# A change to a kernel

A Trainium2 kernel in raw Bass. Each change is traced through the code before it is run; then its result is given, and at the end why.

## The inputs

From the reference program:

~~~python
kernel_name = 'mk_audio_tower_d1_tok_audfeat512_r4_7a560d'
~~~

The reference program's inputs, by name, type and shape:

~~~text
x: float32 [8, 750, 128]
L0_tok_W: float32 [128, 640]
L0_tok_b: float32 [128]
L0_tok_gamma: float32 [128]
L0_tok_beta: float32 [128]
L0_attn_Wq: float32 [128, 128]
L0_attn_bq: float32 [128]
L0_attn_Wk: float32 [128, 128]
L0_attn_bk: float32 [128]
L0_ffn_pos_w: float32 [128, 1, 3]
L0_ffn_pos_b: float32 [128]
L0_ffn_qkv_w: float32 [384, 128]
L0_ffn_qkv_b: float32 [384]
L0_ffn_wo_w: float32 [128, 128]
L0_ffn_wo_b: float32 [128]
~~~

## The kernel

This version passes the check below. Parts that the changes do not touch are left out, as marked.

~~~python
from collections import namedtuple
from contextlib import ExitStack
import concourse.bass as bass
from concourse import mybir
P = 128
F32 = mybir.dt.float32
BF16 = mybir.dt.bfloat16
ALU = mybir.AluOpType
ACT = mybir.ActivationFunctionType
AX = mybir.AxisListType
STEPS = 48
AHEAD = 8
# ... lines 13 to 20 left out
PLACES = {(1, "F"): "h_rows0", (1, "G"): "h_rows1", (6, "F"): "xn_cols0", (7, "F"): "xn_cols1",
# ... lines 22 to 29 left out
END = {(27, "F"): "o_rows0", (31, "F"): "o_rows1", (43, "F"): "o_rows2", (55, "F"): "o_rows3"}
AFTER = {(33, "F"): "o_cols0", (37, "G"): "o_cols1", (44, "F"): "out0", (44, "G"): "out1"}
LAST_END = {(52, "F"): "o_rows3", (54, "F"): "o_cols0", (54, "G"): "o_cols1", (56, "F"): "out0", (56, "G"): "out1"}
GROUP = 4
LANE = 32
VALUES_AT = 52
WARM_MID = {4: 2, 8: 1, 12: 2, 16: 2, 20: 2, 24: 2, 28: 2, 42: 2}
# ... lines 37 to 42 stand in the diff
         "S0.2": "q1", "conv0": "y_cols0", "conv1": "y_cols0", "conv2": "y_cols1",
         "conv3": "y_cols1", "qh0": "conv1", "kh0": "conv1", "qh1": "conv3", "kh1": "conv3", "v0": "conv2",
         "v1": "conv3", "out0": "o_cols0", "out1": "o_cols1"} | {f"A0.{_t}": f"P1.{_t}" for _t in range(6)}
assert all(FIRST <= j < LAST_PERIOD and ((j + AHEAD) % STEPS, slot) not in PLACES for j, slot in list(END) + list(AFTER))
Job = namedtuple("Job", "name batch number bank after")
# ... lines 48 to 59 stand in the diff
            front = b + 1 + (j + AHEAD) // STEPS
            out.append((b, j, front if front < batches else None))
    return out
def timetable(periods):
    jobs, number, held, beside, last = {}, {}, {}, None, periods[-1][0]
    for b, j, front in periods:
        for at in (j, j + 1):
            for slot in "FG":
                if front is not None and (place(at), slot) in PLACES:
                    name, batch = PLACES[place(at), slot], front
                elif (at, slot) == (j, "F") and ending(b, j, front, last + 1) is not None:
                    name, batch = "v1", ending(b, j, front, last + 1)
                elif b >= 0 and (at, slot) in END and not (b == last and END[at, slot] in LAST_END.values()):
                    name, batch = END[at, slot], b
                elif b > 0 and (at, slot) in AFTER:
                    name, batch = AFTER[at, slot], b - 1
                elif b == last and (at, slot) in LAST_END:
                    name, batch = LAST_END[at, slot], b
# ... lines 78 to 84 stand in the diff
                    bank, beside = "beside F", (n, at)
                else:
                    if bank == "F" and beside is not None:
                        after += [beside[0]] if at > beside[1] + 1 else []
                        beside = None
                    held[bank] = n
# ... lines 91 to 93 left out
def audio_tower_kernel(nc: bass.Bass, x, tok_W, tok_b, tok_gamma, tok_beta, attn_Wq, attn_bq, attn_Wk, attn_bk,
                       pos_w, pos_b, qkv_w, qkv_b, wo_w, wo_b, out):
    B, T, C = x.shape
    TAPS = tok_W.shape[1] // C
    N = T - TAPS + 1
    H2 = N // 2
    NT = -(-N // P)
    NP = NT * P
    LAST = N - (NT - 1) * P
    XR = T // NT
    HEADS = 8
    D = C // HEADS
    DA = D + 1
    SCALE = float(C) ** -0.5
    EPS = 1e-5
    WEIGHT_LOADS = 14
    TPB = HEADS * NT
# ... lines 111 to 115 left out
    RQ = len(PAIRS) * D
    qk_parts = nc.dram_tensor("qk_parts", [B, 2, 3, C, NP], BF16, kind="Internal").ap()
    QUARTERS = ((0, H2 // 2 + 1), (H2 // 2 + 1, H2 // 2), (H2, H2 // 2 + 1), (H2 + H2 // 2 + 1, H2 // 2))
    PERIODS = calendar(B)
    JOBS, NUMBER = timetable(PERIODS)
    with ExitStack() as ctx:
        def sb(name, shape, dt=F32):
            return ctx.enter_context(nc.sbuf_tensor(name, shape, dt))
        def sem(name):
            return ctx.enter_context(nc.semaphore(name))
        pair = [ctx.enter_context(nc.psum_tensor(f"pair{i}", [P, 2, 512], F32)) for i in range(4)]
# ... lines 127 to 130 left out
        W_cols = sb("W_cols", [P, TAPS, P])
        Wq_sb = sb("Wq_sb", [P, P])
        Wk_sb = sb("Wk_sb", [P, P])
        qkv_rows = sb("qkv_rows", [P, 3, P])
        qkv_cols = sb("qkv_cols", [P, 3, P])
        wo_rows = sb("wo_rows", [P, P])
        wo_cols = sb("wo_cols", [P, P])
        vec = sb("vec", [P, 6])
        qkvb = sb("qkvb", [P, 2, 1])
        posw = sb("posw", [P, 3])
        vb_row = sb("vb_row", [P, C])
        wob_row = sb("wob_row", [P, C])
        bq_s = sb("bq_s", [P, 1])
        q2b_s = sb("q2b_s", [P, 1])
        posw1 = sb("posw1", [P, 1])
        taps = sb("taps", [P, 3, P])
        real = sb("real", [P, NT])
        neg_half = sb("neg_half", [P, NT])
        x_sb = sb("x_sb", [P, 2, NT, P])
        xT = sb("xT", [P, 2, T])
        hT = sb("hT", [P, B, NP])
# ... lines 152 to 155 left out
        bn_scale = sb("bn_scale", [P, 1])
        bn_tmp = sb("bn_tmp", [P, 1])
        bn_bias = sb("bn_bias", [P, 1])
        hb = sb("hb", [P, NP])
        h1 = sb("h1", [P, NT, P])
        h2 = sb("h2", [P, NT, P])
        ln_stats = sb("ln_stats", [P, NT, 6])
        ln_mv = sb("ln_mv", [P, NT, 2])
        ln_ve = sb("ln_ve", [P, NT])
        ln_pow = sb("ln_pow", [P, NT])
        ln_rstd = sb("ln_rstd", [P, NT])
        xn = sb("xn", [P, NT, P])
        xnT = sb("xnT", [P, NP])
        qT = sb("qT", [P, NP])
        kT = sb("kT", [P, N])
        att_sc = sb("att_sc", [P, N])
        neg_max = sb("neg_max", [P, 1])
        prob = sb("prob", [P, NP])
        row_sum = sb("row_sum", [P, 1])
        row_inv = sb("row_inv", [P, 2])
        probT = sb("probT", [P, NT, P])
        att = sb("att", [P, P])
        yn = sb("yn", [P, NT, P])
        yT = sb("yT", [P, NP + 1])
        y2T = sb("y2T", [P, NP])
        qf = sb("qf", [P, 2, N])
        rem = sb("rem", [P, 2, N])
        parts = sb("parts", [P, 2, 3, NP], BF16)
        v_rows = sb("v_rows", [P, NT, P])
# ... lines 185 to 193 left out
        o_raw = sb("o_raw", [P, HEADS, NT, DA])
        o_inv = sb("o_inv", [P, TPB])
        o_n = sb("o_n", [P, NT, HEADS, D])
        oT = sb("oT", [P, NP])
        proj = sb("proj", [P, NT, P])
        res = sb("res", [P, NT, P])
# ... lines 200 to 212 left out
        s_conv = sem("conv_products")
        s_h = sem("h_in_sbuf")
        s_bst = sem("batch_stats")
# ... lines 216 to 221 stand in the diff
        s_lst = sem("ln_stats_done")
        s_lmv = sem("ln_mv_done")
        s_lve = sem("ln_var_eps")
        s_lpow = sem("ln_power")
        s_lrs = sem("ln_rstd_done")
        s_xn = sem("xn_ready")
        s_yn = sem("yn_ready")
        s_nmax = sem("attn_max")
        s_prob = sem("attn_probs")
        s_rinv = sem("attn_inverse")
        s_h2 = sem("h2_tiles")
        s_resid = sem("residual_with_bias")
        s_p1 = sem("qk_part1")
        s_rem = sem("qk_remainder")
        s_p2 = sem("qk_part2")
        s_p3 = sem("qk_part3")
# ... lines 238 to 257 left out
        s_oinv = sem("o_inverse")
        s_on = sem("o_normalised")
        s_res = sem("result_ready")
        s_out = sem("result_stored")
        def halves(ap):
            return ap.rearrange("p (h n) -> p h n", h=2)
# ... lines 264 to 269 left out
        def copied(eng, name, batch):
            eng.wait_ge(s_drain, NUMBER[name, batch] + 1)
        def periods(eng_period):
            before = None
            for b, j, front in PERIODS:
                eng_period(b, j, front, before)
                before = b, j, front
        def steps(b, j, lag):
            i = j - lag
            n = b * TPB + i
            return (i, n) if 0 <= n < B * TPB and (b >= 0) else (None, None)
# ... lines 281 to 289 stand in the diff
            return (g, number) if b >= 0 and j % GROUP == 2 and 0 <= number < B * GROUPS else (None, None)
        def apart(ins):
            return ins.wait_op(s_id0, 2, "sem-ge")
        block = ctx.enter_context(nc.Block())
        @block.sync
        def _(sp):
            sp.dma_start(W_rows[:], tok_W.rearrange("o (c f) -> o c f", c=TAPS)).then_inc(s_w_tok, 16)
            for u in range(2):
                sp.dma_start(x_sb[0:XR, u], x[u].rearrange("(t p) f -> p t f", p=XR)).then_inc(s_xin[u], 16)
            sp.dma_start(vec[:, 0:1], tok_b.rearrange("(p a) -> p a", a=1)).then_inc(s_w_bias, 16)
# ... lines 300 to 306 left out
            ):
                sp.dma_start(dst, src).then_inc(s_w, 16)
            for j in range(2):
                sp.dma_start(qkvb[:, j, :], qkv_b[C * j:C * (j + 1)].rearrange("(p a) -> p a", a=1)).then_inc(s_w, 16)
            for i, v in enumerate((tok_gamma, tok_beta, attn_bq, attn_bk, pos_b)):
                sp.dma_start(vec[:, i + 1:i + 2], v.rearrange("(p a) -> p a", a=1)).then_inc(s_w, 16)
            with sp.Fori(1, B // 2) as p:
                for u in range(2):
                    sp.wait_ge(s_xps, 2 * p + u - 1)
# ... lines 316 to 324 stand in the diff
                if not (b == 0 and h < 2):
                    sp.wait_ge(s_st, b * TPB + NT * (h - 1))
                c = D * (h % HEADS)
                def wait_stored(w, part):
                    if h % HEADS == 0:
                        sem, each = stored(w, part)
                        sp.wait_ge(sem, each * (fb + 1))
                        sp.sem_inc(s_seen, 1)
                wait_stored(0, 0)
                for i, (row, times) in enumerate(((0, 3), (3, 2), (5, 1))):
                    sp.dma_start(stack[D * row:D * (row + times), u, 0, :],
                                 qk_parts[fb, 0, i:i + 1, c:c + D, :].broadcast_to([times, D, NP])
                                 ).then_inc(s_stack[u], 16)
                wait_stored(1, 0)
                for row, count in ((5, 1), (3, 2), (0, 3)):
                    if row == 0:
# ... lines 341 to 346 stand in the diff
                             ).then_inc(s_out, 16)
                sp.dma_start(out[b, (NT - 1) * P:N, :], res[0:LAST, NT - 1, :]).then_inc(s_out, 16)
            def batch(b):
                for h in range(3, HEADS):
                    load_stack(b, h)
                if b < B - 1:
# ... lines 353 to 357 left out
                if b < B - 1:
                    load_stack(b, HEADS + 2)
            sp.sem_inc(s_out, 16)
            store_parts(0)
            load_stack(0, 0)
            load_stack(0, 1)
# ... lines 364 to 371 stand in the diff
        @block.gpsimd
        def _(pool):
            nc.gpsimd.memset(ident[:], 0.0).then_inc(s_id0, 1)
# ... lines 375 to 412 left out
            def front_ops(p, fb):
# ... lines 414 to 432 left out
                if p in A_AT:
                    t = A_AT.index(p)
                    copied(pool, f"A0.{t}", fb)
                    nc.gpsimd.tensor_tensor(h2[:, t, :], att[:], h1[:, t, :], ALU.add).then_inc(s_h2, 1)
                if p == RESID_AT:
                    pool.wait_ge(s_h2, NT * fb + NT)
                    nc.gpsimd.tensor_tensor(hT[:, fb, :].rearrange("p (t c) -> p t c", t=NT), h2[:],
                                            wob_row[:].unsqueeze(1).broadcast_to([P, NT, P]), ALU.add
                                            ).then_inc(s_resid, 1)
                for w, name, at in ((0, "qh1", QK_AT), (1, "kh1", QK_AT + 2)):
                    if p == at:
# ... lines 444 to 459 stand in the diff
                                            [P, NT, HEADS, D]), ALU.add).then_inc(s_v, 1)
            def result(b):
                copied(pool, "out1", b)
                pool.wait_ge(s_out, 32 * b + 16)
                for f in range(2):
                    nc.gpsimd.tensor_tensor(res[:, 3 * f:3 * f + 3, :].rearrange("p t c -> p (t c)"),
                                            proj[:, 3 * f:3 * f + 3, :].rearrange("p t c -> p (t c)"),
                                            hT[:, b, 3 * P * f:3 * P * (f + 1)], ALU.add).then_inc(s_res, 1)
            def period(b, j, front, before):
# ... lines 469 to 473 left out
                if i is not None:
# ... lines 475 to 478 left out
                    apart(nc.gpsimd.tensor_copy(shift[:, :, RQ:RQ + 1], top_a[:, :, 0:1])).then_inc(s_shift1, 1)
                    pool.wait_ge(s_shift1, twos + 1)
                    nc.gpsimd.tensor_tensor(shift[:, :, RQ + 1:RQ + 2], top_a[:, :, 0:1], shift[:, :, RQ:RQ + 1],
                                            ALU.subtract).then_inc(s_shift, 1)
                if ending(b, j, front, B) is not None:
                    last_parts(1, ending(b, j, front, B))
                if front is not None and place(j) == QK_AT + 2:
# ... lines 486 to 500 stand in the diff
            def mm(o, l, r, start=True, stop=True):
                return nc.tensor.matmul(o, lhsT=l, rhs=r, start=start, stop=stop, skip_group_check=True)
            pe.wait_ge(s_w_tok, 16)
            pe.wait_ge(s_id, 3)
            for c in range(TAPS):
                last = nc.tensor.transpose(pair[0][:, c // 3, P * (c % 3):P * (c % 3 + 1)], W_rows[:, c, :], ident[:])
            last.then_inc(s_wt, 1)
# ... lines 508 to 540 left out
            def turn(bank, blocks, src):
                for n, t in enumerate(blocks):
                    last = nc.tensor.transpose(bank[:, P * n:P * (n + 1)], src(t), ident[:])
                return last
            HALF = (range(0, 3), range(3, NT))
            last_f = []
            def job(b, j, slot, front):
# ... lines 548 to 580 left out
                elif kind == "y_cols":
                    pe.wait_ge(s_yn, NT * fb + 3 * half + 3)
                    last = turn(bank, HALF[half], lambda t: yn[:, t, :])
                elif kind == "conv":
                    first, count = QUARTERS[half]
                    for k in range(3):
                        last = mm(bank[:, 0:count], taps[:, k, :], yT[:, first + k:first + k + count], k == 0, k == 2)
                elif kind in ("qh", "kh"):
                    last = mm(bank[:, 0:H2], qkv_cols[:, ("qh", "kh").index(kind), :], y2T[:, tokens])
                elif kind == "v":
                    for n, k in enumerate(HALF[half]):
                        last = mm(bank[:, P * n:P * (n + 1)], y2T[:, P * k:P * (k + 1)], qkv_cols[:, 2, :])
                elif kind == "o_rows":
# ... lines 594 to 620 stand in the diff
                    last = mm(pair[s][:, f, 0:H2], stack[0:RQ, u, 0, P * (i % NT):P * (i % NT + 1)],
                              stack[0:RQ, u, 1, H2 * f:H2 * (f + 1)])
                last.then_inc(s_sc, 1)
# ... lines 624 to 643 left out
            def products(g, number):
# ... lines 645 to 647 left out
                for k in range(NT):
                    for m in range(GROUP):
                        h = (GROUP * g + m) // NT % HEADS
                        last = mm(pair[3][LANE * m:LANE * (m + 1), 1, 3 * P:4 * P], v_aug[:, k, DA * h:DA * h + LANE],
                                  wT[:, g % 2, k, m, :], k == 0, k == NT - 1)
                last.then_inc(s_pv, 1)
            def period(b, j, front, before):
                i, n = steps(b, j, 0)
                masks, m = steps(b, j, 2)
                late = front is not None and place(j) in A_AT
                if i is not None:
                    scores(b, i, n)
                if masks is not None:
# ... lines 661 to 667 stand in the diff
                    masked(masks + 1, m + 1)
                if late:
                    job(b, j, "F", front)
                g, number = group_at(b, j)
                if g is not None:
                    earlier = JOBS.get((before[0], before[1] + 1, "G", before[2]))
                    if earlier is not None:
                        pe.wait_ge(s_drain, earlier.number + 1)
# ... lines 676 to 688 stand in the diff
            act.wait_ge(s_wt, 1)
            nc.scalar.activation(W_cols[:, 0:3, :], pair[0][:, 0, 0:3 * P], ACT.Copy).then_inc(s_wc, 1)
            nc.scalar.activation(W_cols[:, 3:TAPS, :], pair[0][:, 1, 0:(TAPS - 3) * P], ACT.Copy).then_inc(s_wc, 1)
            def tok(p, first):
                for u in range(2):
# ... lines 694 to 696 left out
                    nc.scalar.activation(halves(xT[:, u, :]), pair[u][:, :, 0:T // 2], ACT.Copy).then_inc(s_xT, 1)
                if first:
                    act.wait_ge(s_w_bias, 16)
                for u in range(2):
                    act.wait_ge(s_conv, 2 * p + u + 1)
                    nc.scalar.activation(halves(hT[:, 2 * p + u, 0:N]), pair[2 + u][:, :, 0:H2], ACT.Relu,
                                         bias=vec[:, 0:1]).then_inc(s_h, 1)
            tok(0, True)
            with act.Fori(1, B // 2) as p:
                tok(p, False)
            act.wait_ge(s_wt, 2)
            nc.scalar.activation(qkv_cols[:], pair[1][:, 0, 0:3 * P], ACT.Copy).then_inc(s_wc, 1)
            nc.scalar.activation(wo_cols[:], pair[1][:, 1, 0:P], ACT.Copy).then_inc(s_wc, 1)
            act.wait_ge(s_bn, 1)
# ... lines 711 to 720 stand in the diff
                half = int(name.split(".")[0][-1])
                t = int(name.split(".")[1]) if "." in name else None
                tokens = slice(H2 * half, H2 * (half + 1))
                tiles = slice(3 * half, 3 * half + 3)
                width = 3 * P
                at = width * half
# ... lines 727 to 805 left out
            def period(b, j, front, before):
# ... lines 807 to 826 left out
                if i is not None:
                    penalty(b, i, n)
                    act.wait_ge(s_row, n // 2 + 1)
                    nc.scalar.activation(
                        stack[RQ:RQ + 2, (i // NT) % 2, 0, P * (i % NT):P * (i % NT + 2)].rearrange("p (s q) -> p s q", s=2),
                        pair[2][RQ:RQ + 2, :, 3 * P:4 * P], ACT.Copy).then_inc(s_rowc, 1)
                if late:
# ... lines 834 to 839 stand in the diff
            nc.vector.memset(stack[RQ:RQ + 2, :, 1, :], -1.0).then_inc(s_ones, 1)
            with dve.Fori(0, B // 2) as p:
                for u in range(2):
                    dve.wait_ge(s_h, 2 * p + u + 1)
                    for f in range(2):
                        nc.vector.bn_stats(stats[:, 2 * p + u, f, :], hT[:, 2 * p + u, H2 * f:H2 * (f + 1)]
                                           ).then_inc(s_bst, 1)
            dve.wait_ge(s_bst, 2 * B)
# ... lines 848 to 858 left out
            def statistics(ln, tiles, fb):
                for t in tiles:
                    if ln == 0:
                        if t in (0, 3):
                            copied(dve, f"h_rows{t // 3}", fb)
                    else:
                        dve.wait_ge(s_h2, NT * fb + t + 1)
                    nc.vector.bn_stats(ln_stats[:, t, :], (h1, h2)[ln][:, t, :]).then_inc(s_lst, 1)
            def aggregates(ln, tiles, fb):
                for t in tiles:
                    dve.wait_ge(s_lst, NT * (2 * fb + ln) + t + 1)
                    apart(nc.vector.bn_aggr(ln_mv[:, t, :], ln_stats[:, t, :])).then_inc(s_lmv, 1)
# ... lines 871 to 892 left out
            def period(b, j, front, before):
# ... lines 894 to 906 left out
                def second_eight(s):
                    dve.wait_ge(s_rest, n + s + 1)
                    if n:
                        dve.wait_ge(s_pen, n + s - 1)
                    apart(nc.vector.max(top_b[:, s, :], rest[:, s, :])).then_inc(s_tb, 1)
                if i is not None:
# ... lines 913 to 921 stand in the diff
                    second_eight(0)
                    without_them(1)
                if front is not None:
# ... lines 925 to 931 stand in the diff
def kernel(**inputs):
    import numpy as _np
    import concourse.bacc as _bacc
# ... lines 935 to 949 left out
~~~

## The check

Each version is built for the chip and then run in the instruction-level simulator with its race detector on. The run must end, and the outputs must be finite and agree with the reference within bounds. A version can fail by a data race, a semaphore race, a deadlock, NaN or inf, wrong values, a read of memory that it has not written, or a refusal by the build. The simulator fills memory that was never written with NaN and refuses most reads of bytes that still belong to an earlier tile.

## Change 1, to the kernel above

~~~diff
--- before.py
+++ after.py
@@ -37,6 +37,8 @@
 WARM_ROWS = {0: 5, 4: 6, 8: 1, 32: 5, 36: 3, 40: 5, 44: 5}
 WARM_END = {4: 1, 8: 1, 12: 1, 16: 1, 20: 1, 24: 1, 26: 1, 42: 2}
 ALONE_MID = {4: 2, 6: 2, 8: 2, 10: 2, 12: 2, 14: 2, 16: 2, 18: 2, 20: 2, 22: 2, 24: 2, 26: 2, 28: 2, 30: 2, 32: 2, 34: 2, 36: 2, 38: 2, 40: 2, 42: 2}
+FILL_ROWS, FILL_COLS = 12, 5
+TAIL_MID, TAIL_ROWS, TAIL_END = {48: 4}, {}, {46: 3, 48: 4, 50: 2, 52: 6}
 ALONE_ROWS = {4: 3, 8: 3, 12: 3, 16: 3, 20: 3, 24: 3, 28: 3, 32: 3, 36: 3, 40: 3, 44: 3}
 ALONE_END = {2: 2, 4: 3, 8: 3, 10: 2, 12: 3, 14: 2, 16: 3, 18: 2, 20: 3, 22: 2, 24: 3, 28: 3, 32: 2, 34: 2, 36: 2, 38: 2, 40: 3}
 NEEDS = {"q0": "xn_cols0", "q1": "xn_cols1", "k0": "xn_cols0", "k1": "xn_cols1", "S0.0": "k0", "S1.0": "k1",
@@ -48,12 +50,11 @@
 def place(j):
     return (j + AHEAD) % STEPS
 def ending(b, j, front, batches):
-    if place(j) == 0 and (front or (b, j) == (batches - 2, STEPS - AHEAD)):
-        return front - 1 if front else batches - 1
+    if place(j) == 0 and (front is None and (b, j) == (batches - 2, STEPS - AHEAD) or front is not None and front > 1):
+        return batches - 1 if front is None else front - 1
     return None
 def calendar(batches):
-    out = [(-1, j, 0) for j in range(-AHEAD, STEPS - AHEAD, 2)]
-    out += [(-1, j, 1) for j in range(-AHEAD, 0, 2)]
+    out = [(-1, j, 1) for j in range(-AHEAD, 0, 2)]
     out += [(0, j, 1) for j in range(0, FIRST, 2)]
     for b in range(batches):
         for j in range(FIRST, LAST_PERIOD, 2):
@@ -78,7 +79,7 @@
                 else:
                     continue
                 n = len(jobs)
-                bank = n % 4 if batch == 0 and b < 0 else slot
+                bank = slot
                 after = [number[NEEDS[name], batch]] if name in NEEDS else []
                 after += [held[bank]] if bank in held else []
                 if bank == "F" and name.startswith("A0"):
@@ -216,6 +217,31 @@
         s_bagg = sem("bn_chain")
         s_bpow = sem("bn_rstd")
         s_bn = sem("bn_affine_ready")
+        s_f_rows = sem("first_h_rows")
+        s_f_h1 = sem("first_h1_in_sbuf")
+        s_f_cols = sem("first_xn_cols")
+        s_f_xT = sem("first_xnT_in_sbuf")
+        s_f_qk = sem("first_qk_products")
+        s_f_qkT = sem("first_qk_in_sbuf")
+        s_f_sc = sem("first_scores")
+        s_f_pcols = sem("first_prob_cols")
+        s_f_probT = sem("first_probT_in_sbuf")
+        s_f_att = sem("first_attention_output")
+        s_f_ycols = sem("first_yn_cols")
+        s_f_yT = sem("first_yT_in_sbuf")
+        s_f_conv = sem("first_conv_products")
+        s_f_y2T = sem("first_y2T_in_sbuf")
+        s_f_qk2 = sem("first_final_qk_products")
+        s_f_qf = sem("first_q_in_sbuf")
+        s_f_kf = sem("first_k_in_sbuf")
+        s_f_remq = sem("first_q_remainder")
+        s_f_remk = sem("first_k_remainder")
+        s_f_q2 = sem("first_q_part2")
+        s_f_k2 = sem("first_k_part2")
+        s_f_q3 = sem("first_q_part3")
+        s_f_k3 = sem("first_k_part3")
+        s_f_v = sem("first_v_products")
+        s_f_vrows = sem("first_v_in_sbuf")
         s_full = sem("job_done")
         s_drain = sem("job_copied_out")
         s_hb = sem("h_normalised")
@@ -281,9 +307,7 @@
         def job_bank(job):
             if job.bank == "beside F":
                 return pair[3][:, 0, 3 * P:4 * P]
-            if job.bank in ("F", "G"):
-                return pair[3][:, "FG".index(job.bank), :]
-            return pair[job.bank // 2][:, job.bank % 2, :]
+            return pair[3][:, "FG".index(job.bank), :]
         def group_at(b, j):
             g = (j - 2) // GROUP - 1
             number = b * GROUPS + g
@@ -316,9 +340,12 @@
                     sp.dma_start(x_sb[0:XR, u], x[2 * p + u].rearrange("(t p) f -> p t f", p=XR)
                                  ).then_inc(s_xin[u], 16)
             def store_parts(fb):
-                for part, ready, before in ((0, s_p1, 4 * fb + 2), (1, s_p2, 2 * fb), (2, s_p3, 2 * fb)):
+                for part, ready, before in ((0, s_p1, 4 * fb + 2), (1, s_p2, 2 * fb - 2), (2, s_p3, 2 * fb - 2)):
                     for w in range(2):
-                        sp.wait_ge(ready, before + w + 1)
+                        if fb or part == 0:
+                            sp.wait_ge(ready, before + w + 1)
+                        else:
+                            sp.wait_ge(((s_f_q2, s_f_k2), (s_f_q3, s_f_k3))[part - 1][w], 2)
                         sp.dma_start(qk_parts[fb, w, part], parts[:, w, part, :]).then_inc(stored(w, part)[0], 16)
             def load_stack(b, h):
                 u, fb = h % 2, b + h // HEADS
@@ -341,6 +368,14 @@
                         wait_stored(1, 2)
                     sp.dma_start(stack[D * row:D * (row + count), u, 1, :], qk_parts[fb, 1, 0:count, c:c + D, :]
                                  ).then_inc(s_stack[u], 16)
+            def store_last_result():
+                sp.wait_ge(s_res, 2 * B - 1)
+                sp.dma_start(out[B - 1, 0:3 * P, :].rearrange("(t p) c -> p t c", p=P), res[:, 0:3, :]
+                             ).then_inc(s_out, 16)
+                sp.wait_ge(s_res, 2 * B)
+                sp.dma_start(out[B - 1, 3 * P:(NT - 1) * P, :].rearrange("(t p) c -> p t c", p=P), res[:, 3:NT - 1, :]
+                             ).then_inc(s_out, 16)
+                sp.dma_start(out[B - 1, (NT - 1) * P:N, :], res[0:LAST, NT - 1, :]).then_inc(s_out, 16)
             def store_result(b):
                 sp.wait_ge(s_res, 2 * b + 2)
                 sp.dma_start(out[b, 0:(NT - 1) * P, :].rearrange("(t p) c -> p t c", p=P), res[:, 0:NT - 1, :]
@@ -364,8 +399,8 @@
             load_stack(0, 2)
             for b in range(B):
                 batch(b)
-            store_result(B - 1)
-            sp.wait_ge(s_out, 32 * B + 16)
+            store_last_result()
+            sp.wait_ge(s_out, 32 * B + 32)
             for w, part in ((0, 0), (1, 0), (1, 2)):
                 sem, each = stored(w, part)
                 sp.wait_ge(sem, each * B)
@@ -444,16 +479,52 @@
                         copied(pool, name, fb)
                         nc.gpsimd.tensor_tensor(rem[:, w, :], qf[:, w, :], parts[:, w, 0, 0:N], ALU.subtract
                                                 ).then_inc(s_rem, 1)
+            def first_deviations(ln, half):
+                done, some = 2 * ln + half + 1, slice(3 * half, 3 * half + 3)
+                pool.wait_ge(s_lmv, NT * ln + 3 * half + 3)
+                apart(nc.gpsimd.tensor_scalar(ln_ve[:, some], ln_mv[:, some, 1], EPS, None, ALU.add)
+                      ).then_inc(s_lve, 1)
+                pool.wait_ge(s_lve, done)
+                nc.gpsimd.tensor_tensor(ln_pow[:, some], ln_ve[:, some], neg_half[:, some], ALU.pow
+                                        ).then_inc(s_lpow, 1)
+                pool.wait_ge(s_lpow, done)
+                nc.gpsimd.tensor_tensor(ln_rstd[:, some], ln_pow[:, some], real[:, some], ALU.mult
+                                        ).then_inc(s_lrs, 1)
+            def first_q_parts(half):
+                tokens = slice(H2 * half, H2 * (half + 1))
+                pool.wait_ge(s_f_qf, half + 1)
+                nc.gpsimd.tensor_tensor(rem[:, 0, tokens], qf[:, 0, tokens], parts[:, 0, 0, tokens], ALU.subtract
+                                        ).then_inc(s_f_remq, 1)
+                pool.wait_ge(s_f_remq, half + 1)
+                nc.gpsimd.tensor_copy(parts[:, 0, 1, tokens], rem[:, 0, tokens]).then_inc(s_f_q2, 1)
+                pool.wait_ge(s_f_q2, half + 1)
+                nc.gpsimd.tensor_tensor(parts[:, 0, 2, tokens], rem[:, 0, tokens], parts[:, 0, 1, tokens], ALU.subtract
+                                        ).then_inc(s_f_q3, 1)
+            def first_residual():
+                pool.wait_ge(s_h2, NT)
+                nc.gpsimd.tensor_tensor(hT[:, 0, :].rearrange("p (t c) -> p t c", t=NT), h2[:],
+                                        wob_row[:].unsqueeze(1).broadcast_to([P, NT, P]), ALU.add
+                                        ).then_inc(s_resid, 1)
+            def first_front():
+                first_deviations(0, 0)
+                first_deviations(0, 1)
+                first_deviations(1, 0)
+                first_deviations(1, 1)
+                first_q_parts(0)
+                first_q_parts(1)
             def last_parts(w, fb):
-                pool.wait_ge(s_rem, 2 * fb + w + 1)
+                pool.wait_ge(s_rem, 2 * (fb - 1) + w + 1)
                 parts_free(pool, w, 1, fb)
                 nc.gpsimd.tensor_copy(parts[:, w, 1, 0:N], rem[:, w, :]).then_inc(s_p2, 1)
-                pool.wait_ge(s_p2, 2 * fb + w + 1)
+                pool.wait_ge(s_p2, 2 * (fb - 1) + w + 1)
                 parts_free(pool, w, 2, fb)
                 nc.gpsimd.tensor_tensor(parts[:, w, 2, 0:N], rem[:, w, :], parts[:, w, 1, 0:N], ALU.subtract
                                         ).then_inc(s_p3, 1)
             def values(fb):
-                copied(pool, "v1", fb)
+                if fb:
+                    copied(pool, "v1", fb)
+                else:
+                    pool.wait_ge(s_f_vrows, 2)
                 nc.gpsimd.tensor_tensor(v_aug[:, :, 0:HEADS * DA].rearrange("p t (h d) -> p t h d", d=DA)[:, :, :, 0:D],
                                         v_rows[:].rearrange("p t (h d) -> p t h d", d=D),
                                         vb_row[:].rearrange("p (h d) -> p h d", d=D).unsqueeze(1).broadcast_to(
@@ -486,15 +557,17 @@
                     last_parts(0, front)
                 if front is not None:
                     front_ops(place(j), front)
-                if b >= 0 and j == (54 if b == B - 1 else 56):
+                if b < 0 and j == -2:
+                    first_residual()
+                if b >= 0 and j == (48 if b == B - 1 else 56):
+                    heads = slice(0, 6 if b == B - 1 else HEADS)
                     pool.wait_ge(s_oinv, b + 1)
-                    nc.gpsimd.tensor_tensor(o_n[:].rearrange("p t h d -> p h t d"), o_raw[:, :, :, 0:D],
-                                            o_inv[:].rearrange("p (h t) -> p h t", t=NT).unsqueeze(3).broadcast_to(
-                                                [P, HEADS, NT, D]), ALU.mult).then_inc(s_on, 1)
+                    nc.gpsimd.tensor_tensor(o_n[:, :, heads, :].rearrange("p t h d -> p h t d"), o_raw[:, heads, :, 0:D],
+                                            o_inv[:].rearrange("p (h t) -> p h t", t=NT)[:, heads, :].unsqueeze(3
+                                            ).broadcast_to([P, heads.stop, NT, D]), ALU.mult).then_inc(s_on, 1)
                 if b > 0 and j == 46:
                     result(b - 1)
-                if b == B - 1 and j == 58:
-                    result(b)
+            first_front()
             periods(period)
         @block.tensor
         def _(pe):
@@ -594,27 +667,119 @@
                     pe.wait_ge(s_o, GROUPS * fb + 3 * half + 3)
                     last = turn(bank, range(3 * half, 3 * half + 3), lambda g: o_heads[:, g, :])
                 elif kind == "o_cols":
-                    pe.wait_ge(s_on, fb + 2)
+                    pe.wait_ge(s_on, fb + 2 + fb // (B - 1))
                     last = turn(bank, HALF[half], lambda t: o_n[:, t, :, :].rearrange("p h d -> p (h d)"))
                 elif kind == "out":
                     for n, k in enumerate(HALF[half]):
                         last = mm(bank[:, P * n:P * (n + 1)], oT[:, P * k:P * (k + 1)], wo_cols[:])
                 last.then_inc(s_full, 1)
-            def warm(b, j, front, with_front, alone):
-                if b < 0 or j >= TPB and b == B - 1:
+            def warm(b, j, front, with_front, alone, tail):
+                if b < 0:
                     return
-                count = (alone if front is None else with_front).get(j % TPB, 0)
+                if j >= TPB - 2 and b == B - 1:
+                    count = tail.get(j, 0)
+                else:
+                    count = (alone if front is None else with_front).get(j % TPB, 0)
                 if count:
                     pe.wait_ge(s_drain, last_f[-1] + 1)
                 for _ in range(count):
                     mm(pair[3][:, 0, 0:P], wo_cols[:], W_cols[:, 0, :])
+            def constants(count, bank):
+                for _ in range(count):
+                    mm(bank[:, 0:P], wo_cols[:], W_cols[:, 0, :])
+            def first_front():
+                a, c, e, g = pair
+                pe.wait_ge(s_hb, 1)
+                for half in range(2):
+                    turn(a[:, half, :], HALF[half], lambda t: hb[:, P * t:P * (t + 1)]).then_inc(s_f_rows, 1)
+                constants(FILL_ROWS, e[:, 0, :])
+                pe.wait_ge(s_xn, 3)
+                turn(c[:, 0, :], HALF[0], lambda t: xn[:, t, :]).then_inc(s_f_cols, 1)
+                constants(2, e[:, 0, :])
+                pe.wait_ge(s_f_xT, 1)
+                mm(e[:, 0, 0:H2], Wq_sb[:], xnT[:, 0:H2]).then_inc(s_f_qk, 1)
+                mm(e[:, 1, 0:H2], Wk_sb[:], xnT[:, 0:H2]).then_inc(s_f_qk, 1)
+                pe.wait_ge(s_xn, NT)
+                turn(c[:, 1, :], HALF[1], lambda t: xn[:, t, :]).then_inc(s_f_cols, 1)
+                pe.wait_ge(s_f_xT, 2)
+                mm(g[:, 0, 0:H2], Wk_sb[:], xnT[:, H2:N]).then_inc(s_f_qk, 1)
+                mm(g[:, 1, 0:H2], Wq_sb[:], xnT[:, H2:N]).then_inc(s_f_qk, 1)
+                pe.wait_ge(s_f_h1, 2)
+                def first_scores(t):
+                    if t >= 2:
+                        pe.wait_ge(s_prob, t - 1)
+                    for f in range(2):
+                        if t == 0:
+                            pe.wait_ge(s_f_qkT, 2 + f)
+                        if t == 2:
+                            pe.wait_ge(s_f_qkT, 4)
+                        last = mm(pair[t % 2][:, f, 0:H2], qT[:, P * t:P * (t + 1)], kT[:, H2 * f:H2 * (f + 1)])
+                    last.then_inc(s_f_sc, 1)
+                first_scores(0)
+                first_scores(1)
+                for t in range(NT):
+                    pe.wait_ge(s_prob, t + 1)
+                    for f in range(2):
+                        if t == 0:
+                            pe.wait_ge(s_f_qkT, 2)
+                        turn(e[:, f, :], HALF[f], lambda j: prob[:, P * j:P * (j + 1)]).then_inc(s_f_pcols, 1)
+                    if t < NT - 2:
+                        first_scores(t + 2)
+                    if t == 4:
+                        pe.wait_ge(s_yn, 3)
+                        turn(a[:, 0, :], HALF[0], lambda t: yn[:, t, :]).then_inc(s_f_ycols, 1)
+                    if t == 5:
+                        pe.wait_ge(s_f_yT, 1)
+                        first_conv(0)
+                        first_conv(1)
+                    pe.wait_ge(s_f_probT, 2 * t + 2)
+                    if t >= 2:
+                        pe.wait_ge(s_h2, t - 1)
+                    elif t == 0:
+                        pe.wait_ge(s_f_qkT, 4)
+                    for k in range(NT):
+                        last = mm(g[:, t % 2, 0:P], probT[:, k, :], xn[:, k, :], k == 0, k == NT - 1)
+                    last.then_inc(s_f_att, 1)
+                pe.wait_ge(s_f_y2T, 2)
+                first_qk(0)
+                constants(FILL_COLS, g[:, 0, :])
+                pe.wait_ge(s_yn, NT)
+                turn(a[:, 1, :], HALF[1], lambda t: yn[:, t, :]).then_inc(s_f_ycols, 1)
+                pe.wait_ge(s_f_yT, 2)
+                first_conv(2)
+                first_conv(3)
+                pe.wait_ge(s_f_y2T, 3)
+                pe.wait_ge(s_f_yT, 1)
+                first_values(0)
+                pe.wait_ge(s_f_y2T, 4)
+                pe.wait_ge(s_f_qf, 1)
+                pe.wait_ge(s_f_kf, 1)
+                first_qk(1)
+                first_values(1)
+            def first_conv(quarter):
+                first, count = QUARTERS[quarter]
+                if quarter >= 2:
+                    pe.wait_ge(s_f_y2T, quarter - 1)
+                for k in range(3):
+                    last = mm(pair[1][:, quarter % 2, 0:count], taps[:, k, :], yT[:, first + k:first + k + count],
+                              k == 0, k == 2)
+                last.then_inc(s_f_conv, 1)
+            def first_qk(half):
+                for w in range(2):
+                    if half == 0 and w == 0:
+                        pe.wait_ge(s_f_probT, 2 * NT)
+                    mm(pair[2][:, w, 0:H2], qkv_cols[:, w, :], y2T[:, H2 * half:H2 * (half + 1)]).then_inc(s_f_qk2, 1)
+            def first_values(half):
+                for n, k in enumerate(HALF[half]):
+                    last = mm(pair[0][:, half, P * n:P * (n + 1)], y2T[:, P * k:P * (k + 1)], qkv_cols[:, 2, :])
+                last.then_inc(s_f_v, 1)
             def scores(b, i, n):
                 s, u = i % 2, (i // NT) % 2
                 if i % NT == 0:
                     pe.wait_ge(s_stack[u], 96 * (b * (HEADS // 2) + i // (2 * NT) + 1))
                 if n == 0:
                     pe.wait_ge(s_ones, 1)
-                    copied(pe, "v1", 0)
+                    pe.wait_ge(s_f_vrows, 2)
                 if n >= 2:
                     pe.wait_ge(s_pen, n - 1)
                 for f in range(2):
@@ -661,7 +826,7 @@
                     masked(masks, m)
                 if not late:
                     job(b, j, "F", front)
-                warm(b, j, front, WARM_MID, ALONE_MID)
+                warm(b, j, front, WARM_MID, ALONE_MID, TAIL_MID)
                 if i is not None:
                     scores(b, i + 1, n + 1)
                 if masks is not None:
@@ -676,13 +841,15 @@
                     if g % GROUPS == 0:
                         pe.wait_ge(s_v, number // GROUPS + 1)
                     products(g, number)
-                warm(b, j, front, WARM_ROWS, ALONE_ROWS)
+                warm(b, j, front, WARM_ROWS, ALONE_ROWS, TAIL_ROWS)
                 if i is not None:
                     rows(n)
-                warm(b, j, front, WARM_END, ALONE_END)
+                warm(b, j, front, WARM_END, ALONE_END, TAIL_END)
                 job(b, j, "G", front)
                 job(b, j + 1, "F", front)
                 job(b, j + 1, "G", front)
+            first_front()
+            pe.wait_ge(s_h2, NT)
             periods(period)
         @block.scalar
         def _(act):
@@ -711,10 +878,81 @@
             act.wait_ge(s_small, 3)
             act.wait_ge(s_mem, 13)
             act.wait_ge(s_ones, 1)
+            def first_front():
+                a, c, e, g = pair
+                nc.scalar.activation(hb[:, 0:N], hT[:, 0, 0:N], ACT.Identity, bias=bn_bias[:], scale=bn_scale[:]
+                                     ).then_inc(s_hb, 1)
+                for half in range(2):
+                    act.wait_ge(s_f_rows, half + 1)
+                    nc.scalar.activation(h1[:, 3 * half:3 * half + 3, :], a[:, half, 0:3 * P], ACT.Copy
+                                         ).then_inc(s_f_h1, 1)
+                act.wait_ge(s_f_cols, 1)
+                nc.scalar.activation(xnT[:, 0:3 * P], c[:, 0, 0:3 * P], ACT.Copy).then_inc(s_f_xT, 1)
+                act.wait_ge(s_f_qk, 1)
+                nc.scalar.activation(qT[:, 0:H2], e[:, 0, 0:H2], ACT.Identity, bias=bq_s[:], scale=SCALE
+                                     ).then_inc(s_f_qkT, 1)
+                act.wait_ge(s_f_qk, 2)
+                nc.scalar.activation(kT[:, 0:H2], e[:, 1, 0:H2], ACT.Identity, bias=vec[:, 4:5]).then_inc(s_f_qkT, 1)
+                act.wait_ge(s_f_cols, 2)
+                nc.scalar.activation(xnT[:, 3 * P:NP], c[:, 1, 0:3 * P], ACT.Copy).then_inc(s_f_xT, 1)
+                act.wait_ge(s_f_qk, 3)
+                nc.scalar.activation(kT[:, H2:N], g[:, 0, 0:H2], ACT.Identity, bias=vec[:, 4:5]).then_inc(s_f_qkT, 1)
+                act.wait_ge(s_f_qk, 4)
+                nc.scalar.activation(qT[:, H2:N], g[:, 1, 0:H2], ACT.Identity, bias=bq_s[:], scale=SCALE
+                                     ).then_inc(s_f_qkT, 1)
+                def first_exp(t):
+                    act.wait_ge(s_nmax, t + 1)
+                    if t:
+                        act.wait_ge(s_rinv, t)
+                    nc.scalar.activation(halves(prob[:, 0:N]), pair[t % 2][:, :, 0:H2], ACT.Exp, bias=neg_max[:],
+                                         accum_out=row_sum[:]).then_inc(s_prob, 1)
+                first_exp(0)
+                for t in range(NT):
+                    for f in range(2):
+                        act.wait_ge(s_f_pcols, 2 * t + f + 1)
+                        nc.scalar.activation(probT[:, 3 * f:3 * f + 3, :], e[:, f, 0:3 * P], ACT.Copy
+                                             ).then_inc(s_f_probT, 1)
+                    if t < NT - 1:
+                        first_exp(t + 1)
+                    if t == 4:
+                        act.wait_ge(s_f_ycols, 1)
+                        nc.scalar.activation(yT[:, 1:1 + 3 * P], a[:, 0, 0:3 * P], ACT.Copy).then_inc(s_f_yT, 1)
+                    if t == 5:
+                        first_conv(0)
+                        first_conv(1)
+                first_qk(0)
+                act.wait_ge(s_f_ycols, 2)
+                nc.scalar.activation(yT[:, 1 + 3 * P:1 + NP], a[:, 1, 0:3 * P], ACT.Copy).then_inc(s_f_yT, 1)
+                first_conv(2)
+                first_conv(3)
+                first_values(0)
+                first_qk(1)
+                first_values(1)
+            def first_conv(quarter):
+                first, count = QUARTERS[quarter]
+                act.wait_ge(s_f_conv, quarter + 1)
+                nc.scalar.activation(y2T[:, first:first + count], pair[1][:, quarter % 2, 0:count], ACT.Identity,
+                                     bias=vec[:, 5:6]).then_inc(s_f_y2T, 1)
+            def first_qk(half):
+                tokens = slice(H2 * half, H2 * (half + 1))
+                act.wait_ge(s_f_qk2, 2 * half + 1)
+                nc.scalar.activation(parts[:, 0, 0, tokens], pair[2][:, 0, 0:H2], ACT.Identity, bias=q2b_s[:], scale=SCALE
+                                     ).then_inc(s_p1, 1)
+                nc.scalar.activation(qf[:, 0, tokens], pair[2][:, 0, 0:H2], ACT.Identity, bias=q2b_s[:], scale=SCALE
+                                     ).then_inc(s_f_qf, 1)
+                act.wait_ge(s_f_qk2, 2 * half + 2)
+                nc.scalar.activation(parts[:, 1, 0, tokens], pair[2][:, 1, 0:H2], ACT.Identity, bias=qkvb[:, 1, :]
+                                     ).then_inc(s_p1, 1)
+            def first_values(half):
+                act.wait_ge(s_f_v, half + 1)
+                nc.scalar.activation(v_rows[:, 3 * half:3 * half + 3, :], pair[0][:, half, 0:3 * P], ACT.Copy
+                                     ).then_inc(s_f_vrows, 1)
             def copy_out(b, j, slot, front):
                 if (b, j, slot, front) not in JOBS:
                     return
                 name, fb, number, _, _ = JOBS[b, j, slot, front]
+                if fb == B - 1 and name in ("out0", "out1"):
+                    return
                 act.wait_ge(s_full, number + 1)
                 bank = job_bank(JOBS[b, j, slot, front])
                 kind = name.split(".")[0][:-1]
@@ -834,6 +1072,7 @@
                     copy_out(b, j, "F", front)
                 copy_out(b, j, "G", front)
                 copy_out(b, j + 1, "F", front)
+            first_front()
             periods(period)
         @block.vector
         def _(dve):
@@ -913,9 +1152,11 @@
                     first_eight(0)
                 if front is not None:
                     early_ops(place(j), front)
-                if b >= 0 and j == (54 if b == B - 1 else 56):
-                    copied(dve, "o_rows3", b)
-                    nc.vector.reciprocal(o_inv[:], o_raw[:].rearrange("p h t d -> p (h t) d")[:, :, D]).then_inc(s_oinv, 1)
+                if b >= 0 and j == (46 if b == B - 1 else 56):
+                    copied(dve, "o_rows2" if b == B - 1 else "o_rows3", b)
+                    some = slice(0, 36 if b == B - 1 else TPB)
+                    nc.vector.reciprocal(o_inv[:, some], o_raw[:].rearrange("p h t d -> p (h t) d")[:, some, D]
+                                         ).then_inc(s_oinv, 1)
                 if i is not None:
                     without_them(0)
                     first_eight(1)
@@ -925,7 +1166,79 @@
                     late_ops(place(j), front)
                 if i is not None:
                     second_eight(1)
+            def last_heads():
+                copied(dve, "o_rows3", B - 1)
+                nc.vector.reciprocal(o_inv[:, 36:TPB], o_raw[:].rearrange("p h t d -> p (h t) d")[:, 36:TPB, D]
+                                     ).then_inc(s_oinv, 1)
+                dve.wait_ge(s_oinv, B + 1)
+                nc.vector.tensor_tensor(o_n[:, :, 6:HEADS, :].rearrange("p t h d -> p h t d"), o_raw[:, 6:HEADS, :, 0:D],
+                                        o_inv[:, 36:TPB].rearrange("p (h t) -> p h t", t=NT).unsqueeze(3).broadcast_to(
+                                            [P, 2, NT, D]), ALU.mult).then_inc(s_on, 1)
+            def last_result():
+                dve.wait_ge(s_out, 32 * (B - 1) + 16)
+                for f in range(2):
+                    dve.wait_ge(s_full, NUMBER[f"out{f}", B - 1] + 1)
+                    nc.vector.tensor_tensor(res[:, 3 * f:3 * f + 3, :].rearrange("p t c -> p (t c)"),
+                                            pair[3][:, f, 0:3 * P],
+                                            hT[:, B - 1, 3 * P * f:3 * P * (f + 1)], ALU.add).then_inc(s_res, 1)
+            def first_front():
+                rows = pair[0]
+                for half in range(2):
+                    dve.wait_ge(s_f_rows, half + 1)
+                    for t in range(3 * half, 3 * half + 3):
+                        nc.vector.bn_stats(ln_stats[:, t, :], rows[:, half, P * (t % 3):P * (t % 3 + 1)]
+                                           ).then_inc(s_lst, 1)
+                    aggregates(0, range(3 * half, 3 * half + 3), 0)
+                for half in range(2):
+                    dve.wait_ge(s_lrs, half + 1)
+                    dve.wait_ge(s_f_h1, half + 1)
+                    for t in range(3 * half, 3 * half + 3):
+                        nc.vector.tensor_scalar(xn[:, t, :], h1[:, t, :], ln_mv[:, t, 0:1], ln_rstd[:, t:t + 1],
+                                                ALU.subtract, ALU.mult).then_inc(s_xn, 1)
+                def first_max(t):
+                    dve.wait_ge(s_f_sc, t + 1)
+                    nc.vector.tensor_reduce(neg_max[:], pair[t % 2][:, :, 0:H2], AX.XY, ALU.max, negate=True
+                                            ).then_inc(s_nmax, 1)
+                first_max(0)
+                for t in range(NT):
+                    dve.wait_ge(s_prob, t + 1)
+                    nc.vector.reciprocal(row_inv[:, t % 2:t % 2 + 1], row_sum[:]).then_inc(s_rinv, 1)
+                    if t < NT - 1:
+                        first_max(t + 1)
+                    if t == 3:
+                        first_scaled(0)
+                    dve.wait_ge(s_f_att, t + 1)
+                    dve.wait_ge(s_rinv, t + 1)
+                    nc.vector.scalar_tensor_tensor(h2[:, t, :], pair[3][:, t % 2, 0:P], row_inv[:, t % 2:t % 2 + 1],
+                                                   h1[:, t, :], ALU.mult, ALU.add).then_inc(s_h2, 1)
+                    statistics(1, (t,), 0)
+                    aggregates(1, (t,), 0)
+                first_scaled(1)
+                first_k_parts(0)
+                first_k_parts(1)
+            def first_scaled(half):
+                dve.wait_ge(s_lrs, 2 + half + 1)
+                for t in range(3 * half, 3 * half + 3):
+                    nc.vector.tensor_scalar(yn[:, t, :], h2[:, t, :], ln_mv[:, t, 0:1], ln_rstd[:, t:t + 1],
+                                            ALU.subtract, ALU.mult).then_inc(s_yn, 1)
+            def first_k_parts(half):
+                tokens = slice(H2 * half, H2 * (half + 1))
+                dve.wait_ge(s_f_qk2, 2 * half + 2)
+                nc.vector.tensor_scalar(qf[:, 1, tokens], pair[2][:, 1, 0:H2], qkvb[:, 1, :], None, ALU.add
+                                        ).then_inc(s_f_kf, 1)
+                dve.wait_ge(s_f_kf, half + 1)
+                dve.wait_ge(s_p1, 2 * half + 2)
+                nc.vector.tensor_tensor(rem[:, 1, tokens], qf[:, 1, tokens], parts[:, 1, 0, tokens], ALU.subtract
+                                        ).then_inc(s_f_remk, 1)
+                dve.wait_ge(s_f_remk, half + 1)
+                nc.vector.tensor_copy(parts[:, 1, 1, tokens], rem[:, 1, tokens]).then_inc(s_f_k2, 1)
+                dve.wait_ge(s_f_k2, half + 1)
+                nc.vector.tensor_tensor(parts[:, 1, 2, tokens], rem[:, 1, tokens], parts[:, 1, 1, tokens], ALU.subtract
+                                        ).then_inc(s_f_k3, 1)
+            first_front()
             periods(period)
+            last_heads()
+            last_result()
 _INS = ['x', 'L0_tok_W', 'L0_tok_b', 'L0_tok_gamma', 'L0_tok_beta', 'L0_attn_Wq', 'L0_attn_bq', 'L0_attn_Wk',
         'L0_attn_bk', 'L0_ffn_pos_w', 'L0_ffn_pos_b', 'L0_ffn_qkv_w', 'L0_ffn_qkv_b', 'L0_ffn_wo_w', 'L0_ffn_wo_b']
 _OUTS = [((8, 746, 128), 'float32')]
~~~

### Trace

1. Hunks in order.
- Constants: FILL_ROWS 12, FILL_COLS 5, TAIL_* counts.
- `ending`, `calendar`, `timetable`: batch 0's front leaves the periods; job banks become F/G of `pair[3]` only.
- 25 semaphores `s_f_*`.
- SP: `store_parts(0)` waits on the new ones; s_p2/s_p3 counts drop by 2; `store_last_result` adds 48 to s_out.
- Pool: `first_deviations`, `first_q_parts`, `first_residual`; `o_n` split by heads; last `result` removed.
- PE: `first_front` over pair[0..3]; tail warm-ups; `o_cols` count.
- ACT: `first_front` copies; last `out0`/`out1` copies dropped.
- DVE: `first_front`, `last_heads`, `last_result`, reciprocal split.

2. Sizes: B=8, C=128, NT=6, N=746, H2=373. QUARTERS are (0,187), (187,186), (373,187), (560,186).

3. Is the layer-norm chain complete? DVE gives s_lst 1..3, aggregates gives s_lmv 3, Pool `first_deviations(0,0)` runs with done=1, DVE waits `s_lrs, half + 1`. For ln=1 half 0 Pool waits s_lmv 9, reached after h2 tiles 0..2; done=3, and DVE at t=3 waits s_lrs 3 before waiting for att 4. No cycle. The ln=1 overwrite of ln_rstd follows s_lmv 9, which follows `s_f_att`, which follows `pe.wait_ge(s_xn, NT)`, so the old readers are finished.

4. Scores. ACT increments s_f_qkT in the order q0, k0, k1, q1. t=0 waits 2 then 3. t=2 reads qT 256..383, crossing 373, and waits 4. pair[0] was read by h1 copies (s_f_h1 2) and bn_stats (behind s_xn 6). scores(2) waits s_prob 1, so exp(0) is done. `neg_max` is rewritten after s_prob t+1; `row_sum` after s_rinv t. Closed.

5. pair[2] transposes: t=0 waits s_f_qkT 2, so both e banks are read; for t=1 the previous trip waited s_f_probT 2. ACT's rewrite of probT waits for s_f_pcols of the next t, which PE issues after the att products; the Trainium skill's TensorE page says MATMULs complete in program order. These hold.

6. pair[3] attention products use bank t%2. t=0 waits s_f_qkT 4. t=2 waits s_h2 1 (tile 0 read), t=3 waits 2, t=4 waits 3, t=5 waits s_h2 4, meaning tiles 0..3 are read. After the loop, att(4) in g[:,0] has a known reader, h2(4), whose s_h2 would be 5. PE has not yet waited for 5.

7. What comes next on PE? `pe.wait_ge(s_f_y2T, 2)`, `first_qk(0)` with `s_f_probT, 2 * NT`, then `constants(FILL_COLS, g[:, 0, :])`. That is five matmuls writing `pair[3][:,0,0:128]`, precisely the bytes DVE reads in `scalar_tensor_tensor(h2[:, 4, :], pair[3][:, 0, 0:P], ...)`. Does an indirect chain close it? s_f_y2T 2 comes from ACT after exp(5) and the probT copies. exp(5) waits s_nmax 6 and s_rinv 5. On DVE in trip t=4 the order is reciprocal (s_rinv 5), `first_max(5)` (s_nmax 6), then `s_f_att 5` and h2(4). Both signals precede h2(4). PE's s_prob 6 inherits only them. ACT's conv copies wait only on s_f_conv, which PE makes itself. s_yn was last waited at 3, signalled in DVE trip 3. The following `pe.wait_ge(s_yn, NT)` would cover h2(4), but it stands after the constants.

8. So PE's write to g[:,0] and DVE's read for h2(4) are unordered, on the same bank and bytes. In ordinary timing DVE is probably through, because exp(5), two probT copies and two conv copies lie between; the wrong value would be rare, but the order is missing for a race detector. att(5) in g[:,1] is untouched by the constants; only bank 0 is concerned.

9. Read pairs across engines: after `s_f_rows` both ACT (`h1` copy) and DVE (`bn_stats`) read a[:,half] with no order between them; after s_f_qk2 2 ACT's `parts[:, 1, 0]` and DVE's `qf[:, 1]` both read pair[2][:,1]. The Trainium skill's PSUM page says such a read-against-read pair on one bank and quadrant raises PSUM_COLLISION. Whether the simulator flags pure reads is not shown. It points the same way as step 8.

10. Remaining banks: yn turn into a[:,0] at t=4 follows s_prob 5, exp(4) done. conv(0), conv(1) into pair[1] follow s_prob 6. conv(2) and conv(3) wait s_f_y2T 1 and 2. Conv quarter 3 reads yT up to column 747, token 746, written by the second yT copy. `first_qk(1)` waits s_f_qf 1 and s_f_kf 1, and s_f_y2T 4 comes behind ACT's earlier reads in its FIFO.

11. Parts counts: s_p1 goes q0, k0, q1, k1 = 1..4; store waits 3 and 4. DVE `s_p1, 2*half + 2` gives k0 at 2 and k1 at 4. s_rem, s_p2, s_p3 now start at batch 1, and 2(fb-1)+w+1 gives 1 for fb=1, w=0. Consistent.

12. Tail. s_out: 16 + 7·32 + 48 = 288 = 32·8+32. s_res: 14 from Pool, then 15 and 16. `o_cols` for fb=7 waits 10. With the starting one implied by fb+2, seven batches and two halves give 10. `o_rows2` completes groups 0..8, 36 head-tiles, matching `slice(0, 36)` and six heads. No hang here. The start of s_on is in lines left out.

13. Weighing: no deadlock, missing write or refusal was found in the printed lines. The missing order at `constants(FILL_COLS, g[:, 0, :])` exists on every run, reinforced by the unordered shared bank reads. The values would probably be right, so the forecast is that the race detector reports a data race on pair[3], or a bank conflict in the same front.

Verdict before the run: it fails with a data race (chance of passing: 22 in 100).

### Result

The version failed with a data race.

~~~text
PsumBankConflict: PSUM bank conflict (core 0): Activation READ(pair0) and the earlier DVE READ(pair0) both use PSUM bank 0, partitions 0-31, and nothing orders them: the earlier instruction is DVE instruction #25 and engine Activation is only synchronized with DVE instructions through #22.
Prior Instruction I-20165 : DVE BNStats out=[dt.float32@ln_stats_set+12:[[36, 128], [1, 6]]] in=[dt.float32@pair0_set+256:[[1024, 128], [1, 128]]]  update:S[ln_stats_done]++1
Current Instruction I-15844 : ACT Activation wait:S[first_h_rows]>=1 out=[dt.float32@h1_set:[[768, 128], [1, 384]]] in=[dt.float32@pair0_set:[[1024, 128], [1, 384]], 0, 1, 0] func=ActivationFunctionType.Copy  update:S[first_h1_in_sbuf]++1
~~~

## Trying a fix

Step 9 names it: ACT's `h1` copy conflicts with `bn_stats` at `pair0+256`, the third tile, DVE instruction #25, in bank 0. ACT must wait for `s_lst`. Step 9's `pair[2][:, 1]` reads and step 8's `pair[3][:, 0]` constants need ordering waits too.

~~~diff
--- before.py
+++ after.py
@@ -743,4 +743,5 @@
                 pe.wait_ge(s_f_y2T, 2)
                 first_qk(0)
+                pe.wait_ge(s_h2, NT - 1)
                 constants(FILL_COLS, g[:, 0, :])
                 pe.wait_ge(s_yn, NT)
@@ -885,4 +886,5 @@
                 for half in range(2):
                     act.wait_ge(s_f_rows, half + 1)
+                    act.wait_ge(s_lst, 3 * half + 3)
                     nc.scalar.activation(h1[:, 3 * half:3 * half + 3, :], a[:, half, 0:3 * P], ACT.Copy
                                          ).then_inc(s_f_h1, 1)
@@ -1225,8 +1227,8 @@
                 tokens = slice(H2 * half, H2 * (half + 1))
                 dve.wait_ge(s_f_qk2, 2 * half + 2)
+                dve.wait_ge(s_p1, 2 * half + 2)
                 nc.vector.tensor_scalar(qf[:, 1, tokens], pair[2][:, 1, 0:H2], qkvb[:, 1, :], None, ALU.add
                                         ).then_inc(s_f_kf, 1)
                 dve.wait_ge(s_f_kf, half + 1)
-                dve.wait_ge(s_p1, 2 * half + 2)
                 nc.vector.tensor_tensor(rem[:, 1, tokens], qf[:, 1, tokens], parts[:, 1, 0, tokens], ALU.subtract
                                         ).then_inc(s_f_remk, 1)
~~~

`s_lst` 3 and 6 put both `h1` copies behind the statistics, `s_p1` 2 and 4 put each DVE read of `pair[2][:, 1]` behind ACT's, and `s_h2` 5 covers the fifth attention tile. None of these signals waits on anything that its new waiter issues after the new wait, so no cycle arises. The remaining risk lies in left-out waits whose counts batch 0 now feeds differently, and in the tail, which the first failure hid. That risk is moderate. Chance of passing: 77 in 100.

The patched version passed the check.

The run confirms that the printed conflict is gone and that no later one shows in this check (the patched version was not run on a chip). The patch cures the fault by ordering the accesses. It gives up the overlap of ACT's `h1` copy with DVE's `bn_stats`, and of the two `pair[2][:, 1]` reads. In the patch the `s_h2` and `s_p1` waits come together with the `s_lst` wait, so neither is proven needed alone.

## Why change 1 failed

The deciding rule is per bank and quadrant: two engines may not use one PSUM bank and quadrant at once, even when both only read. The Trainium skill's PSUM page states it, reads against reads included, and the check enforces it.

Before the change `statistics` first waited `copied(dve, ...)` and then read `h1`, so DVE did not share the bank with ACT's copy.

A chip would be exposed too: by that page overlapping reads raise PSUM_COLLISION and mostly return wrong data.

The trace in hindsight. Step 9 decided it: its first pair is the one reported. Its open doubt, "Whether the simulator flags pure reads is not shown", is settled: it does.

Step 13 puts the weight wrongly with "a data race on pair[3]" first. The conflict met first is on `pair[0]`, at the opening of the front, which step 13 forecasts only as the alternative, "a bank conflict in the same front".

Steps 7 and 8 recount correctly, though no message shows their fault; the patched version adds `pe.wait_ge(s_h2, NT - 1)`. The second pair of step 9 is not reported either; the patched version orders it by the earlier `s_p1` wait. Step 12's start of `s_on` rests on left-out lines; the passing run agrees with it.

To carry over. When a change lets two engines access one PSUM bank and quadrant, check that a wait, direct or through a chain, orders them against each other. Two reads already conflict, on the same columns or on different ones, and a shared producer signal does not order them. For filler matmuls, look for such an order behind the last reader on each engine of the bank and quadrants they overwrite.
